# A change to a kernel

A Trainium2 kernel in raw Bass. Each change is traced through the code before it is run; then its result is given, and at the end why.

## The inputs

From the reference program:

~~~python
kernel_name = 'mk_seq_preln_d1_jaxref_r4_3aadac'
_drawn_inputs = setup_inputs
def setup_inputs(seed: int=0):
    np.random.seed(seed)
    _w = jnp.asarray
    def _L0_attn_setup():
        import jax, jax.numpy as jnp
        import numpy as np
        B, S, D = (4, 256, 512)
        H, G = (16, 2)
        HD = D // H
        def rotate_half(x):
            x1, x2 = (x[..., :x.shape[-1] // 2], x[..., x.shape[-1] // 2:])
            return jnp.concatenate([-x2, x1], axis=-1)
        key = jax.random.key(seed)
        ks = jax.random.split(key, 9)
        scale = 0.02
        return {'x': jax.random.normal(ks[0], (B, S, D), jnp.float32), 'wq': jax.random.normal(ks[1], (D, D), jnp.float32) * scale, 'bq': jnp.zeros((D,), jnp.float32), 'wk': jax.random.normal(ks[2], (D, G * HD), jnp.float32) * scale, 'bk': jnp.zeros((G * HD,), jnp.float32), 'wv': jax.random.normal(ks[3], (D, G * HD), jnp.float32) * scale, 'bv': jnp.zeros((G * HD,), jnp.float32), 'wo': jax.random.normal(ks[4], (D, D), jnp.float32) * scale, 'bo': jnp.zeros((D,), jnp.float32)}
    _L0_attn_in = _L0_attn_setup()
    def _L0_ffn_setup():
        import jax, jax.numpy as jnp
        import numpy as np
        E4M3_MAX = 448.0
        def _quant_e4m3(t):
            amax = jnp.max(jnp.abs(t)).astype(jnp.float32)
            scale = jnp.maximum(amax / E4M3_MAX, 1e-12)
            fp8 = (t.astype(jnp.float32) / scale).astype(jnp.float8_e4m3fn)
            return (fp8, scale)
        def _scaled_mm(a_fp8, b_fp8, sa, sb):
            acc = jnp.matmul(a_fp8.astype(jnp.float32), b_fp8.astype(jnp.float32))
            return (acc * (sa * sb)).astype(jnp.bfloat16)
        key = jax.random.key(seed)
        k1, k2 = jax.random.split(key)
        x = jax.random.normal(k1, (4, 512, 512), dtype=jnp.bfloat16)
        weight = (jax.random.normal(k2, (512, 512), dtype=jnp.bfloat16) * 0.02).astype(jnp.bfloat16)
        return {'x': x, 'weight': weight}
    _L0_ffn_in = _L0_ffn_setup()
    _d = {'L0_attn_x': _L0_attn_in['x'], 'L0_attn_wq': _L0_attn_in['wq'], 'L0_attn_bq': _L0_attn_in['bq'], 'L0_attn_wk': _L0_attn_in['wk'], 'L0_attn_bk': _L0_attn_in['bk'], 'L0_attn_wv': _L0_attn_in['wv'], 'L0_attn_bv': _L0_attn_in['bv'], 'L0_attn_wo': _L0_attn_in['wo'], 'L0_attn_bo': _L0_attn_in['bo'], 'L0_ffn_weight': _L0_ffn_in['weight']}
    _x0 = _d['L0_attn_x']
    _d['L0_attn_x'] = jax.random.normal(jax.random.fold_in(jax.random.key(seed), 1), (2, 2048, 512), dtype=_x0.dtype)
    del _x0
    return _d
def setup_inputs(seed=0):
    import zlib
    import numpy as np
    out = dict(_drawn_inputs(seed))
    spreads = {'L0_attn_bq': (0.0, 0.8),
     'L0_attn_bk': (0.0, 0.8),
     'L0_attn_bv': (0.0, 0.1),
     'L0_attn_bo': (0.0, 0.1)}
    factors = {'L0_attn_wq': 8.0, 'L0_attn_wk': 8.0, 'L0_attn_wv': 8.0}
    for name, (base, spread) in spreads.items():
        noise = np.random.default_rng([zlib.crc32(name.encode()), seed]).standard_normal(out[name].shape)
        drawn = base * np.exp(spread * noise) if base else spread * noise
        out[name] = jnp.asarray(drawn.astype(out[name].dtype))
    for name, factor in factors.items():
        out[name] = (out[name] * factor).astype(out[name].dtype)
    return out
~~~

## The kernel

This version passes the check below. Parts that the changes do not touch are left out, as marked.

~~~python
from contextlib import ExitStack, contextmanager
import numpy as np
import concourse.bass as bass
from concourse import mybir
F32 = mybir.dt.float32
F32R = mybir.dt.float32r
BF16 = mybir.dt.bfloat16
U32 = mybir.dt.uint32
ALU = mybir.AluOpType
ACT = mybir.ActivationFunctionType
AX = mybir.AxisListType
ds = bass.ds
P = 128
EPS = 1e-5
E4M3_MAX = 448.0
class Steps:
    def __init__(self, eng, sem):
        self.eng, self.sem, self.base, self.k = eng, sem, 0, 0
    def did(self, ins):
        ins.then_inc(self.sem, 1)
        self.k += 1
    def settle(self):
        self.eng.wait_ge(self.sem, self.base + self.k)
    @contextmanager
    def loop(self, count, per):
        base, k = self.base, self.k
        with self.eng.Fori(0, count) as i:
            self.base, self.k = base + k + i * per, 0
            yield i
            assert self.k == per, (self.k, per)
        self.base, self.k = base, k + count * per
def layer(nc, x, wq, bq, wk, bk, wv, bv, wo, bo, w_ffn, rope_cos, rope_sin, out):
    B, S, D = x.shape
    HD = rope_cos.shape[1]
    H, G = wq.shape[1] // HD, wk.shape[1] // HD
    KC = D // P
    NT = S // P
    T_ALL = B * NT
    QB = 512
    NQ = S // QB
    TQ = QB // P
    HG = H // G
    QUAD = P // HD
    NQUAD = HG // QUAD
    NC = S // P
    SUM = 4
    KVW = 2 * G * HD
    QKW = D + G * HD
    NR = QKW // HD
    SHIFT_ROW = 3 * HD
    SCALE = 1.0 / HD
    M_LIMIT = 40.0
# ... lines 53 to 55 left out
    with ExitStack() as ctx:
        def sb(name, shape, dt):
            return ctx.enter_context(nc.sbuf_tensor(name, shape, dt))
        def psum(name, shape, dt):
            return ctx.enter_context(nc.psum_tensor(name, shape, dt))
        def sem(name):
            return ctx.enter_context(nc.semaphore(name))
        xs = sb("xs", [P, T_ALL, D], F32)
# ... lines 64 to 72 left out
        q_rot = sb("q_rot", [P, G * NT * HG * HD], F32)
# ... lines 74 to 76 left out
        q_split = sb("q_split", [P, 2, QUAD, P], F32)
        q_stack = sb("q_stack", [P, 2, QUAD, QB], F32R)
        work = sb("work", [P, 10240], F32)
        neg_max = sb("neg_max", [P, SHIFT_ROW + 16], F32)
        stats = sb("stats", [P, T_ALL, 6], F32)
# ... lines 82 to 93 left out
        RING = 4
# ... lines 95 to 121 left out
        x_landed = [sem(f"x_landed{c}") for c in range(4)]
        w_landed = sem("w_landed")
# ... lines 124 to 134 left out
        w_stored = sem("w_stored")
        var_ready = sem("var_ready")
        rstd_ready = sem("rstd_ready")
        norm_ready = sem("norm_ready")
# ... lines 139 to 143 left out
        k_copied = sem("k_copied")
        waited = sem("waited")
        k_made = sem("k_made")
        xn_ready = sem("xn_ready")
# ... lines 148 to 150 left out
        proj_read = sem("proj_read")
        qk_ready = sem("qk_ready")
        squared = sem("squared")
        cos_done = sem("cos_done")
        tile_rotated = sem("tile_rotated")
        k_turned = sem("k_turned")
        k_stored = sem("k_stored")
        kv_current = sem("kv_current")
        q_hi = sem("q_hi")
        q_parted = sem("q_parted")
        q_turned = sem("q_turned")
        q_stored = sem("q_stored")
        pre_scores = sem("pre_scores")
        pre_maxed = sem("pre_maxed")
        pre_turned = sem("pre_turned")
        neg_ready = sem("neg_ready")
        rows_ready = sem("rows_ready")
        shift_stored = sem("shift_stored")
        scores_ready = sem("scores_ready")
# ... lines 170 to 177 left out
        att_projected = sem("att_projected")
        res_added = sem("res_added")
        y_amax = sem("y_amax")
        y_amax_all = sem("y_amax_all")
# ... lines 182 to 189 left out
        stats_done = sem("stats_done")
# ... lines 191 to 193 left out
        QUADS = NQ * NQUAD
        BQ = G * QUADS
        BODY = 8
        def exp_no(n, c, s):
            return n * (2 * NC) + (2 * c + s + 1)
        ADDS = 2 * (SUM - 1)
        def adds_no(n, c, s):
            return n * (NC // SUM * ADDS) + (c // SUM * ADDS + 2 * (max(c % SUM, 1) - 1) + s + 1)
        def built(n, b):
            return (n + b) * TQ + (TQ + 1)
        COUNT_AT = [6, 10, 14]
        TURN_AT = [4, 7, 11, 13]
        def flat(a):
            return a.rearrange("p a n -> p (a n)")
        @block.sync
        def _(sp):
            def load_x(b):
                for c in range(4):
                    t = b * NT + c * (NT // 4)
                    sp.dma_start(xs[:, t:t + NT // 4, :], x_t[:, t:t + NT // 4, :]).then_inc(x_landed[c], 16)
            def load_w_in():
                sp.dma_start(w_in[:, :, 0:D], wq.rearrange("(c p) n -> p c n", p=P)).then_inc(w_in_landed, 16)
                sp.dma_start(w_in[:, :, D:D + G * HD], wk.rearrange("(c p) n -> p c n", p=P))\
                    .then_inc(w_in_landed, 16)
                sp.dma_start(w_in[:, :, D + G * HD:D + KVW], wv.rearrange("(c p) n -> p c n", p=P))\
                    .then_inc(w_in_landed, 16)
            load_x(0)
            load_w_in()
            sp.dma_start(b_in[:, 0:D], bq.partition_broadcast(P)).then_inc(w_landed, 16)
            sp.dma_start(b_in[:, D:D + G * HD], bk.partition_broadcast(P)).then_inc(w_landed, 16)
            sp.dma_start(b_in[:, D + G * HD:D + KVW], bv.partition_broadcast(P)).then_inc(w_landed, 16)
            sp.dma_start(b_out[:], bo.partition_broadcast(P)).then_inc(w_landed, 16)
            sp.dma_start(cos_t[:], rope_cos[:, 0:HD // 2].rearrange("(t p) n -> p t n", p=P)).then_inc(w_landed, 16)
            sp.dma_start(sin_t[:], rope_sin.rearrange("(t p) n -> p t n", p=P)).then_inc(w_landed, 16)
            sp.dma_start(w_out[:], wo.rearrange("(c p) n -> p c n", p=P)).then_inc(w_out_landed, 16)
            for c in range(4):
                sp.wait_ge(x_landed[c], 16)
            load_x(1)
            for b in range(1, B):
                sp.wait_ge(att_stored, b * BQ + 2)
                sp.wait_ge(w_in_landed, b * 48)
                load_w_in()
            sp.wait_ge(att_stored, B * BQ + 2)
            sp.dma_start(w_ffn_rows, w_ffn.rearrange("(c p) n -> p c n", p=P)).then_inc(w_ffn_landed, 16)
            with sp.Fori(0, T_ALL // 2) as tp:
                for u in range(2):
                    sp.wait_ge(final_ready, tp * 2 + u + 3)
                    sp.dma_start(out_t[ds(tp * 2 + u, 1)].rearrange("a p d -> (a p) d"),
                                 final[:, u]).then_inc(out_stored[u], 16)
            for u in range(2):
                sp.wait_ge(out_stored[u], 16 + 16 * (T_ALL // 2))
        @block.gpsimd
        def _(pool):
            step = Steps(pool, pool_step)
            step.did(pool.memset(ident[:], 0.0))
            step.did(pool.memset(half[:], -0.5))
            step.did(pool.memset(plus_half[:], 0.5))
            step.settle()
            step.did(pool.affine_select(out=ident[:], in_=ident[:], compare_op=ALU.not_equal, fill=1.0,
                                        base=0, pattern=[[-1, P]], channel_multiplier=1))
            step.settle()
            pool.tensor_copy(ident_bf[:], ident[:]).then_inc(consts_made, 1)
            pool.wait_ge(w_landed, 16 * 6)
            def part(k, tt, start):
                u = tt % 2
                qs = q_split[:, u].rearrange("p h (s r n) -> p h s r n", s=2, r=2)
                q_new = q_rot[:, ds(start, QUAD * HD)].rearrange("p (h n) -> p h n", h=QUAD)[:, :, None, :]\
                    .broadcast_to([P, QUAD, 2, HD])
                pool.wait_ge(q_turned, k * TQ + tt + 1)
                pool.sem_inc(waited, 1)
                pool.tensor_copy(qs[:, :, 0].bitcast(F32R), q_new).then_inc(q_hi, 1)
                pool.wait_ge(q_hi, k * TQ + tt + 1)
                pool.sem_inc(waited, 1)
                pool.tensor_tensor(qs[:, :, 1], q_new, qs[:, :, 0], ALU.subtract).then_inc(q_parted, 1)
            def build(k, f, quad):
                for tt in range(TQ):
                    part(k, tt, (f * TQ + tt) * (HG * HD) + quad * (QUAD * HD))
            with pool.Fori(0, B) as b:
                pool.wait_ge(var_ready, b + 1)
                pool.tensor_tensor(mom[:, 2, ds(b * NT, NT)], mom[:, 1, ds(b * NT, NT)], half[:, 0:NT], ALU.pow)\
                    .then_inc(rstd_ready, 1)
                pool.wait_ge(rstd_ready, b + 1)
                pool.tensor_tensor(mom[:, 7, ds(b * NT, NT)], mom[:, 0, ds(b * NT, NT)],
                                   mom[:, 2, ds(b * NT, NT)], ALU.mult).then_inc(norm_ready, 1)
                with pool.Fori(0, NT // 2) as tp:
                    for u in range(2):
                        t = tp * 2 + u
                        T = b * NT + t
                        pool.wait_ge(xn_ready, T + 1)
                        tile = xs[:, ds(T, 1), :].rearrange("p a d -> p (a d)")
                        pool.tensor_tensor(tile, tile, b_out[:], ALU.add).then_inc(bias_added, 1)
                        pool.wait_ge(qk_ready, T + 1)
                        pool.wait_ge(tile_rotated, T + 1)
                        pool.tensor_tensor(rot_cos[:, u].rearrange("p (h n) -> p h n", n=HD // 2),
                                           qk_raw[:, u].rearrange("p (h n) -> p h n", n=HD // 2),
                                           cos_t[:, ds(t, 1), :].broadcast_to([P, 2 * NR, HD // 2]), ALU.mult)\
                            .then_inc(cos_done, 1)
                pool.wait_ge(norms_ready, b + 1)
                pool.sem_inc(waited, 1)
                pool.partition_all_reduce(bound[:, 2:4], bound[:, 0:2], P, bass.bass_isa.ReduceOp.max)\
                    .then_inc(norms_all, 1)
                pool.wait_ge(norms_all, b + 1)
                pool.tensor_tensor(bound[:, 4:6], bound[:, 2:4], plus_half[:], ALU.pow).then_inc(root_ready, 1)
                build(b * (BQ + 1), 0, 0)
                with pool.Fori(0, G * NQ) as f:
                    for i in range(NQUAD):
                        n = b * BQ + f * NQUAD + i
                        pool.wait_ge(att_stored, n + 1)
                        build(n + b + 1, f if i == 0 else (f + 1) % (G * NQ), 1 - i)
            pool.wait_ge(w_amax, 1)
            pool.partition_all_reduce(sc[:, 1:2], sc[:, 0:1], P, bass.bass_isa.ReduceOp.max)\
                .then_inc(w_amax_all, 1)
            pool.wait_ge(var_ready, B + 1)
            pool.tensor_tensor(mom[:, 2, :], mom[:, 1, :], half[:], ALU.pow).then_inc(rstd_ready, 1)
            pool.wait_ge(y_amax, 1)
            pool.partition_all_reduce(sc[:, 9:10], sc[:, 8:9], P, bass.bass_isa.ReduceOp.max)\
                .then_inc(y_amax_all, 1)
            with pool.Fori(0, T_ALL // 2) as tp:
                for u in range(2):
                    T = tp * 2 + u
                    pool.wait_ge(ffn_scaled, T + 3)
                    pool.wait_ge(out_stored[u], tp * 16 + 16)
                    pool.tensor_tensor(final[:, u], xs[:, ds(T, 1), :].rearrange("p a d -> p (a d)"),
                                       ffn_bf[:, u], ALU.add).then_inc(final_ready, 1)
        @block.vector
        def _(dve):
            step = Steps(dve, dve_step)
            def quantise(us):
                for u in us:
                    step.did(dve.tensor_scalar(y_pow[:, u].bitcast(U32), y[:, u].bitcast(U32), 0x7F800000, None,
                                               ALU.bitwise_and))
                step.settle()
                for u in us:
                    step.did(dve.tensor_scalar(y_pow[:, u], y_pow[:, u], 2.0 ** -6, 1.5 * 2.0 ** 20,
                                               ALU.max, ALU.mult))
                step.settle()
                for u in us:
                    step.did(dve.tensor_tensor(y_sum[:, u], y[:, u], y_pow[:, u], ALU.add))
                step.settle()
                return [dve.tensor_tensor(y_q[:, u], y_sum[:, u], y_pow[:, u], ALU.subtract) for u in us]
            def scales(col):
                step.did(dve.tensor_scalar(sc[:, col + 1:col + 2], sc[:, col:col + 1], 1.0 / E4M3_MAX, 1e-12,
                                           ALU.mult, ALU.max))
                step.settle()
                step.did(dve.reciprocal(sc[:, col + 2:col + 3], sc[:, col + 1:col + 2]))
                step.settle()
            def moments(first, n):
                st = lambda k: stats[:, ds(first, n), k:k + 1].rearrange("p t a -> p (t a)")
                m = lambda k: mom[:, k, ds(first, n)]
                step.did(dve.tensor_tensor(m(0), st(1), st(4), ALU.add))
                step.did(dve.tensor_tensor(m(3), st(1), st(4), ALU.subtract))
                step.did(dve.tensor_tensor(m(4), st(2), st(5), ALU.add))
                step.settle()
                step.did(dve.tensor_scalar(m(0), m(0), -0.5, None, ALU.mult))
                step.did(dve.tensor_tensor(m(5), m(3), m(3), ALU.mult))
                step.did(dve.tensor_scalar(m(4), m(4), 1.0 / D, EPS, ALU.mult, ALU.add))
                step.settle()
                return dve.scalar_tensor_tensor(out=m(1), in0=m(5), scalar=0.25, in1=m(4),
                                                op0=ALU.mult, op1=ALU.add)
# ... lines 353 to 361 left out
            step.did(dve.memset(one_row[:], 0.0))
            step.settle()
            step.did(dve.memset(one_row[SHIFT_ROW:SHIFT_ROW + 1, :], 1.0))
            def attention(b, general):
                def find_maxima(p, through):
                    for c in range(NC):
                        for s in range(2):
                            dve.wait_ge(pre_scores, exp_no(p, c, s))
                            top = tops[:, s * 1024:s * 1024 + 1024]
                            if c == 0:
                                dve.wait_ge(adds_done, ADDS + through * (NC // SUM * ADDS))
                                dve.tensor_copy(top, S_ps[s][:]).then_inc(pre_maxed, 1)
                            else:
                                dve.wait_ge(pre_maxed, exp_no(p, c - 1, s))
                                dve.tensor_tensor(top, S_ps[s][:], top, ALU.max).then_inc(pre_maxed, 1)
                    dve.wait_ge(pre_turned, p + 1)
                    for s in range(2):
                        dve.tensor_reduce(neg_max[:, SHIFT_ROW + 8 * s:SHIFT_ROW + 8 * s + 8],
                                          S_ps[s][:].rearrange("p (e n) -> p e n", e=8), AX.X, ALU.max,
                                          negate=True).then_inc(neg_ready, 1)
                def normalise(n, i, place):
                    dve.wait_ge(acc_ready, n + 2)
                    dve.wait_ge(q_parted, (n + b) * TQ + 2 * TQ)
                    dve.reciprocal(place, den_ps[:]).then_inc(recip_done, 1)
                    dve.wait_ge(recip_done, n + 1)
                    dve.tensor_tensor(place, acc_pair[:, i * QB:(i + 1) * QB], place, ALU.mult)\
                        .then_inc(att_stored, 1)
                with dve.Fori(0, G) as g:
                    gg = b * G + g
                    if general:
                        find_maxima(gg * (QUADS + 1), gg * QUADS)
                    with dve.Fori(0, NQ) as qb:
                        for i in range(NQUAD):
                            n = gg * QUADS + qb * NQUAD + i
                            place = lambda k: q_rot[:, ds(((g * NQ + qb) * NQUAD + k) * QB, QB)]
                            for c in range(NC):
                                if c % SUM == 0:
                                    continue
                                for s in range(2):
# ... lines 401 to 403 left out
                                    if c % SUM == 1:
                                        if e == 1:
                                            dve.wait_ge(acc_ready, n + 1)
                                        else:
                                            dve.wait_ge(sums_used, n * (NC // SUM - 1) + max(e - 1, 0) + 1)
                                        a = expo[:, (2 * (c - 1) + s) % (2 * RING)]
                                    else:
                                        dve.wait_ge(adds_done, ADDS + adds_no(n, c - 1, s))
                                        a = add
                                    dve.tensor_tensor(add, a, expo[:, (2 * c + s) % (2 * RING)], ALU.add)\
                                        .then_inc(adds_done, 1)
                                if i == 1 and c == 1:
                                    normalise(n - 1, 0, place(0))
                            if general:
                                find_maxima(n + gg + 1, n + 1)
                            if i == 1:
                                normalise(n, 1, place(1))
            BATCH = 6 + 1 + 7 * NT + 5
            def twice(a, h):
                return a[:, :, None, :].broadcast_to([P, h, 2, HD])
            heads = lambda a: a.rearrange("p (h n) -> p h n", n=HD)
            with step.loop(B, BATCH) as b:
                for c in range(4):
                    dve.wait_ge(x_landed[c], b * 16 + 16)
                    dve.sem_inc(waited, 1)
                    with dve.Fori(c * (NT // 4), (c + 1) * (NT // 4)) as t:
                        dve.bn_stats(stats[:, ds(b * NT + t, 1), :].rearrange("p a k -> p (a k)"),
                                     xs[:, ds(b * NT + t, 1), :].rearrange("p a d -> p (a d)"))\
                            .then_inc(stats_done, 1)
                dve.wait_ge(stats_done, b * NT + NT)
                moments(b * NT, NT).then_inc(var_ready, 1)
                step.did(dve.memset(norm2_max[:], 0.0))
                step.settle()
                dve.sem_inc(waited, 1)
                dve.wait_ge(w_landed, 16 * 6)
                def add_bias(tt, t, T):
                    u = tt % 2
                    dve.wait_ge(projected, T + 3)
                    dve.tensor_tensor(qk_raw[:, u], proj_ps[u][:, 0:QKW], b_in[:, 0:QKW], ALU.add)\
                        .then_inc(qk_ready, 1)
                    dve.tensor_tensor(v_all[:, ds(t, 1), :].rearrange("p a n -> p (a n)"),
                                      proj_ps[u][:, QKW:D + KVW], b_in[:, QKW:D + KVW], ALU.add)\
                        .then_inc(proj_read, 1)
                def rotate(tt, t, T):
                    u = tt % 2
                    q = heads(qk_raw[:, u])
                    dve.wait_ge(qk_ready, T + 1)
                    for s in range(2):
                        h0, h1 = s * (HD // 2), (1 - s) * (HD // 2)
                        sin_b = sin_t[:, ds(t, 1), h0:h0 + HD // 2].broadcast_to([P, NR, HD // 2])
                        step.did(dve.tensor_tensor(heads(rot_sin)[:, :, h0:h0 + HD // 2],
                                                   q[:, :, h1:h1 + HD // 2], sin_b, ALU.mult))
                    dve.wait_ge(squared, T + 1)
                    step.did(dve.tensor_reduce(norm2[:, 0:NR], heads(squares[:, u]), AX.X, ALU.add))
                    step.settle()
                    step.did(dve.tensor_tensor(norm2_max[:], norm2_max[:], norm2[:, 0:NR], ALU.max))
                    dve.wait_ge(cos_done, T + 1)
                    k_new = rot_sin[:, D:QKW]
                    step.did(dve.tensor_tensor(k_new, rot_cos[:, u, D:QKW], rot_sin[:, D:QKW], ALU.add))
                    step.did(dve.tensor_tensor(
                        q_rot[:].rearrange("p (g t n) -> p g t n", g=G, t=NT)[:, :, ds(t, 1), :]
                        .rearrange("p g a n -> p g (a n)"),
                        rot_cos[:, u, 0:D].rearrange("p (g n) -> p g n", g=G),
                        rot_sin[:, 0:D].rearrange("p (g n) -> p g n", g=G), ALU.add))
                    step.settle()
                    ks = k_split[:, ds(t, 1)].rearrange("p a g (r s n) -> p (a g) r s n", r=2, s=2)
                    step.did(dve.tensor_copy(ks[:, :, :, 0, :].bitcast(F32R), twice(heads(k_new), G)))
                    step.settle()
                    dve.tensor_tensor(ks[:, :, :, 1, :], twice(heads(k_new), G), ks[:, :, :, 0, :],
                                      ALU.subtract).then_inc(tile_rotated, 1)
                    dve.wait_ge(tile_rotated, T + 3)
                with step.loop(NT // BODY, BODY * 7) as tb:
                    at = lambda tt: (tt, tb * BODY + tt, b * NT + tb * BODY + tt)
                    add_bias(*at(0))
                    for tt in range(1, BODY):
                        add_bias(*at(tt))
                        rotate(*at(tt - 1))
                    rotate(*at(BODY - 1))
                step.settle()
                step.did(dve.tensor_reduce(bound[:, 0:1], norm2_max[:, 0:H], AX.X, ALU.max))
                step.settle()
                dve.tensor_reduce(bound[:, 1:2], norm2_max[:, H:NR], AX.X, ALU.max).then_inc(norms_ready, 1)
                dve.wait_ge(root_ready, b + 1)
                step.did(dve.scalar_tensor_tensor(out=bound[:, 6:7], in0=bound[:, 4:5], scalar=1.001 * SCALE,
                                                  in1=bound[:, 5:6], op0=ALU.mult, op1=ALU.mult))
                step.settle()
                step.did(dve.tensor_scalar(bound[:, 7:8], bound[:, 6:7], M_LIMIT, None, ALU.is_le))
                step.did(dve.tensor_scalar(bound[:, 8:9], bound[:, 6:7], M_LIMIT, -1.0, ALU.min, ALU.mult))
                step.settle()
                step.did(dve.tensor_tensor(shift[:], bound[:, 7:8], bound[:, 8:9], ALU.mult))
                step.settle()
                dve.tensor_copy(small[:], bound[0:1, 7:8]).then_inc(bound_ready, 1)
                dve.wait_ge(bound_ready, b + 1)
                dve.sem_inc(waited, 1)
                general = dve.value_load(small[0:1, 0:1], min_val=0, max_val=1) < 1
                with dve.If(general):
                    attention(b, True)
                with dve.Else():
                    attention(b, False)
                    dve.sem_inc(pre_maxed, G * (QUADS + 1) * 2 * NC)
                    dve.sem_inc(neg_ready, G * (QUADS + 1) * 2)
                with dve.Fori(0, NT // 2) as tp:
                    for u in range(2):
                        T = b * NT + tp * 2 + u
                        tile = lambda: xs[:, ds(T, 1), :].rearrange("p a d -> p (a d)")
                        dve.wait_ge(att_projected, T + 3)
                        dve.wait_ge(bias_added, T + 1)
                        dve.tensor_tensor(tile(), X_ps[u][:], tile(), ALU.add).then_inc(res_added, 1)
                        dve.wait_ge(res_added, T + 3)
                        dve.bn_stats(stats[:, ds(T, 1), :].rearrange("p a k -> p (a k)"), tile()).then_inc(stats2_done, 1)
                        dve.tensor_reduce(amax[:, 0, ds(T, 1)], tile(), AX.X, ALU.max).then_inc(stats2_done, 1)
                        dve.tensor_reduce(amax[:, 1, ds(T, 1)], tile(), AX.X, ALU.min).then_inc(stats2_done, 1)
            dve.wait_ge(w_ffn_landed, 16)
            dve.tensor_reduce(sc[:, 0:1], w_ffn_rows.rearrange("p c n -> p (c n)"), AX.X, ALU.max,
                              apply_absolute_value=True).then_inc(w_amax, 1)
            dve.wait_ge(stats2_done, 3 * T_ALL)
            moments(0, T_ALL).then_inc(var_ready, 1)
            dve.wait_ge(var_ready, B + 1)
            for k in range(2):
                step.did(dve.tensor_tensor(amax[:, k, :], amax[:, k, :], mom[:, 0, :], ALU.add))
            dve.wait_ge(rstd_ready, B + 1)
            step.settle()
            for k in range(2):
                step.did(dve.tensor_tensor(amax[:, k, :], amax[:, k, :], mom[:, 2, :], ALU.mult))
            step.settle()
            dve.tensor_reduce(sc[:, 8:9], amax[:].rearrange("p k t -> p (k t)"), AX.X, ALU.max,
                              apply_absolute_value=True).then_inc(y_amax, 1)
            dve.wait_ge(w_amax_all, 1)
            scales(1)
            for c in range(0, KC, 2):
                for u in range(2):
                    step.did(dve.tensor_scalar(y[:, u], w_ffn_rows[:, c + u, :], sc[:, 3:4], None, ALU.mult))
                step.settle()
                if c:
                    dve.wait_ge(w_turned, c)
# ... lines 539 to 544 left out
            step.did(dve.tensor_scalar(mom[:, 6, :], mom[:, 2, :], sc[:, 11:12], None, ALU.mult))
            step.settle()
            dve.tensor_tensor(mom[:, 5, :], mom[:, 0, :], mom[:, 6, :], ALU.mult).then_inc(scale_ready, 1)
            dve.wait_ge(w_turned, KC)
# ... lines 549 to 555 left out
        def _(act):
            act.wait_ge(proj_read, 1)
            act.activation(spare[:, 31:32], spare[:, 0:1], ACT.Exp).then_inc(act_step, 1)
            def store_queries(k, tt, i):
                act.wait_ge(q_turned, k + 3)
                act.activation(q_stack[:, i, :, tt * P:(tt + 1) * P],
                               turn_ps[:].rearrange("p (h n) -> p h n", h=QUAD), ACT.Copy).then_inc(q_stored, 1)
            def attention(b, general):
                def store_shift(p, i):
                    act.wait_ge(rows_ready, p + 1)
                    for s in range(2):
                        act.activation(
                            flat(q_stack[SHIFT_ROW:SHIFT_ROW + 1, i, 2 * s:2 * s + 2, :]),
                            S_ps[s][SHIFT_ROW:SHIFT_ROW + 1, :], ACT.Copy).then_inc(shift_stored, 1)
                with act.Fori(0, G) as g:
# ... lines 571 to 579 left out
                    act.wait_ge(proj_read, (b + 1) * NT + 2)
                    act.activation(v_cur[:], v_all[:, :, ds(g * HD, HD)], ACT.Copy).then_inc(kv_current, 1)
                    if general:
                        store_shift(gg * (QUADS + 1), 0)
                    with act.Fori(0, NQ) as qb:
                        for i in range(NQUAD):
                            n = gg * QUADS + qb * NQUAD + i
                            for c in range(NC):
# ... lines 588 to 593 left out
                                if c in TURN_AT:
                                    tt = TURN_AT.index(c)
                                    store_queries((n + b + 1) * TQ + tt, tt, 1 - i)
                            if general:
                                store_shift(n + gg + 1, 1 - i)
            with act.Fori(0, B) as b:
                def normed(tt, T):
                    u = tt % 2
                    act.wait_ge(xn_turned, T + 1)
                    act.activation(xn[:, u], xs[:, ds(T, 1), :].rearrange("p a d -> p (a d)"), ACT.Identity,
                                   bias=mom[:, 7, ds(T, 1)], scale=mom[:, 2, ds(T, 1)]).then_inc(xn_ready, 1)
                def store_turned(tt, T):
                    u = tt % 2
                    act.wait_ge(xn_turned, T + 3)
                    act.wait_ge(projected, T + 1)
                    act.activation(xnt[:, u].rearrange("p k n -> p (k n)"), S_ps[0][:, u * D:(u + 1) * D],
                                   ACT.Copy).then_inc(xnt_stored, 1)
                def square(tt, T):
                    act.wait_ge(qk_ready, T + 1)
                    act.wait_ge(tile_rotated, T + 1)
                    act.activation(squares[:, tt % 2], qk_raw[:, tt % 2], ACT.Square).then_inc(squared, 1)
                with act.Fori(0, NT // BODY) as tb:
                    at = lambda tt: (tt, b * NT + tb * BODY + tt)
                    act.wait_ge(norm_ready, b + 1)
                    act.wait_ge(att_stored, b * BQ + 2)
                    act.wait_ge(res_added, b * NT + 1)
                    normed(*at(0))
                    for tt in range(1, BODY):
                        normed(*at(tt))
                        store_turned(*at(tt - 1))
                        if tt >= 2:
                            square(*at(tt - 2))
                    store_turned(*at(BODY - 1))
                    square(*at(BODY - 2))
                    square(*at(BODY - 1))
                for r in range(4):
                    act.wait_ge(k_turned, b * 4 + r + 1)
                    act.activation(
                        k_stack[:, :, r * QB:(r + 1) * QB].rearrange("p g (t n) -> p t g n", t=4),
                        S_ps[r % 2][:].rearrange("p (t g n) -> p t g n", t=4, g=G), ACT.Copy)\
                        .then_inc(k_stored, 1)
                for tt in range(TQ):
                    store_queries(b * (BQ + 1) * TQ + tt, tt, 0)
                act.wait_ge(k_stored, b * 4 + 6)
                act.wait_ge(bound_ready, b + 1)
                act.sem_inc(waited, 1)
                general = act.value_load(small[0:1, 0:1], min_val=0, max_val=1) < 1
                with act.If(general):
                    attention(b, True)
                with act.Else():
                    attention(b, False)
                    act.sem_inc(k_made, G)
                    act.sem_inc(shift_stored, G * (QUADS + 1) * 2)
                act.wait_ge(att_stored, (b + 1) * BQ + 2)
                with act.Fori(0, NQ) as qb:
                    for tt in range(TQ):
                        T = b * NT + qb * TQ + tt
# ... lines 651 to 662 left out
            with act.Fori(0, T_ALL // BODY) as tb:
                def normed2(tt):
                    T, u = tb * BODY + tt, tt % 2
                    act.wait_ge(y_ready, T + 1)
                    act.activation(y[:, u], xs[:, ds(T, 1), :].rearrange("p a d -> p (a d)"), ACT.Identity,
                                   bias=mom[:, 5, ds(T, 1)], scale=mom[:, 6, ds(T, 1)]).then_inc(y_normed, 1)
                def product(tt):
                    T, u = tb * BODY + tt, tt % 2
                    act.wait_ge(y_turned, T + 3)
                    act.activation(y_t[:, u].rearrange("p k n -> p (k n)"), S_ps[u][:].bitcast(BF16)[:, 0:D],
                                   ACT.Copy).then_inc(yt_stored, 1)
                    act.wait_ge(ffn_done, T + 1)
                    act.wait_ge(final_ready, T + 1)
                    act.activation(ffn_bf[:, u], X_ps[u][:], ACT.Copy, scale=sc[:, 12:13]).then_inc(ffn_scaled, 1)
# ... lines 677 to 686 left out
        def _(pe):
            def attention(b, general):
                def scores_of(s, i, c, rows):
                    for j in range(2):
                        mm = pe.matmul(S_ps[s][:, j * QB:(j + 1) * QB], k_stack[0:rows, 0, c * P:(c + 1) * P],
                                       q_stack[0:rows, i, 2 * s + j, :], start=True, stop=True)
                    return mm
                def find_maxima(p, i):
                    for c in range(NC):
                        for s in range(2):
                            if c:
                                pe.wait_ge(pre_maxed, exp_no(p, c - 1, s))
                            scores_of(s, i, c, SHIFT_ROW).then_inc(pre_scores, 1)
                    pe.wait_ge(pre_maxed, exp_no(p, NC - 1, 1))
                    for e in range(16):
                        mm = pe.transpose(S_ps[e // 8][:, e % 8 * P:(e % 8 + 1) * P],
                                          tops[:, e * P:(e + 1) * P], ident[:])
                    mm.then_inc(pre_turned, 1)
                    pe.wait_ge(neg_ready, p * 2 + 2)
                    for e in range(16):
                        mm = pe.transpose(S_ps[e // 8][0:SHIFT_ROW + 1, e % 8 * P:(e % 8 + 1) * P],
                                          neg_max[:, e:e + SHIFT_ROW + 1], ident[:])
                    mm.then_inc(rows_ready, 1)
                    pe.wait_ge(shift_stored, p * 2 + 2)
                def score(n, i, c, s):
                    pe.wait_ge(exp_done, exp_no(n, c, s))
                    scores_of(s, i, c, P).then_inc(scores_ready, 1)
                def weigh(n, i, c):
                    pe.wait_ge(exp_done, exp_no(n, c, 1) + 2)
                    if c == 0:
                        pe.wait_ge(att_stored, n + 1)
                    for j in range(QUAD):
                        mm = pe.matmul(acc_pair[j * HD:(j + 1) * HD, i * QB:(i + 1) * QB], v_cur[:, c, :],
                                       expo[:, (2 * c + j // 2) % (2 * RING), j % 2 * QB:(j % 2 + 1) * QB],
                                       start=(c == 0), stop=(c == NC - 1), tile_position=(0, j * HD))
                    mm.then_inc(pv_done, 1)
                def count(n, e):
                    pe.wait_ge(adds_done, ADDS + adds_no(n, e * SUM + SUM - 1, 1))
                    if e == 0:
                        pe.wait_ge(att_stored, n + 2)
                    for j in range(QUAD):
                        mm = pe.matmul(den_ps[j * HD:(j + 1) * HD, :], ones[:], sums[e % 2][:, j * QB:(j + 1) * QB],
                                       start=(e == 0), stop=(e == NC // SUM - 1), tile_position=(0, j * HD))
                    return mm
                with pe.Fori(0, G) as g:
# ... lines 732 to 736 left out
                    if general:
                        pe.wait_ge(exp_done, exp_no(first, 0, 1))
                        pe.sem_inc(waited, 1)
                        pe.wait_ge(k_made, gg + 1)
                        find_maxima(gg * (QUADS + 1), 0)
                    for s in range(2):
                        score(first, 0, 0, s)
                    with pe.Fori(0, NQ) as qb:
                        for i in range(NQUAD):
                            n = first + qb * NQUAD + i
                            for c in range(1, NC):
                                score(n, i, c, 0)
                                if c >= 2:
                                    weigh(n, i, c - 2)
                                score(n, i, c, 1)
                                if c in COUNT_AT:
                                    count(n, COUNT_AT.index(c)).then_inc(sums_used, 1)
                                if c in TURN_AT:
                                    tt = TURN_AT.index(c)
                                    turn_queries((n + b + 1) * TQ + tt, tt)
                            pe.wait_ge(q_stored, built(n + 1, b))
                            if general:
                                pe.wait_ge(exp_done, exp_no(n, NC - 1, 1) + 2)
                                pe.sem_inc(waited, 1)
                                find_maxima(n + gg + 1, 1 - i)
                            score(n + 1, 1 - i, 0, 0)
                            weigh(n, i, NC - 2)
                            score(n + 1, 1 - i, 0, 1)
                            weigh(n, i, NC - 1)
                            count(n, NC // SUM - 1).then_inc(acc_ready, 1)
            def turn_queries(k, tt):
                pe.wait_ge(q_parted, k + 1)
                pe.wait_ge(q_stored, k + 1)
                for h in range(QUAD):
                    mm = pe.transpose(turn_ps[:, h * P:(h + 1) * P], q_split[:, tt % 2, h, :], ident[:])
                mm.then_inc(q_turned, 1)
            pe.wait_ge(consts_made, 1)
            with pe.Fori(0, B) as b:
                def turn(tt, T):
                    u = tt % 2
                    pe.wait_ge(xn_ready, T + 1)
                    pe.wait_ge(xnt_stored, T + 1)
                    for k in range(KC):
                        mm = pe.transpose(S_ps[0][:, u * D + k * P:u * D + (k + 1) * P],
                                          xn[:, u, k * P:(k + 1) * P], ident[:])
                    mm.then_inc(xn_turned, 1)
                def project(tt, T):
                    u = tt % 2
                    pe.wait_ge(xnt_stored, T + 3)
                    pe.wait_ge(proj_read, T + 1)
                    for k in range(KC):
                        pe.matmul(proj_ps[u][:, 0:D], xnt[:, u, k, :], w_in[:, k, 0:D],
                                  start=(k == 0), stop=(k == KC - 1))
                        mm = pe.matmul(proj_ps[u][:, D:D + KVW], xnt[:, u, k, :], w_in[:, k, D:D + KVW],
                                       start=(k == 0), stop=(k == KC - 1))
                    mm.then_inc(projected, 1)
                pe.wait_ge(w_in_landed, (b + 1) * 48)
                pe.sem_inc(waited, 1)
                with pe.Fori(0, NT // BODY) as tb:
                    at = lambda tt: (tt, b * NT + tb * BODY + tt)
                    turn(*at(0))
# ... lines 798 to 801 left out
                pe.wait_ge(tile_rotated, (b + 1) * NT + 2)
                pe.sem_inc(waited, 1)
                for r in range(4):
                    pe.wait_ge(k_stored, b * 4 + r + 1)
                    for t in range(4):
                        for g in range(G):
                            e = t * G + g
                            mm = pe.transpose(S_ps[r % 2][:, e * P:(e + 1) * P], k_split[:, 4 * r + t, g, :],
                                              ident[:])
                    mm.then_inc(k_turned, 1)
                for tt in range(TQ):
                    turn_queries(b * (BQ + 1) * TQ + tt, tt)
                pe.wait_ge(bound_ready, b + 1)
                pe.sem_inc(waited, 1)
                general = pe.value_load(small[0:1, 0:1], min_val=0, max_val=1) < 1
                with pe.If(general):
                    attention(b, True)
                with pe.Else():
                    attention(b, False)
                    pe.sem_inc(pre_scores, G * (QUADS + 1) * 2 * NC)
                    pe.sem_inc(pre_turned, G * (QUADS + 1))
                    pe.sem_inc(rows_ready, G * (QUADS + 1))
                pe.wait_ge(w_out_landed, 16)
                with pe.Fori(0, NT // 2) as tp:
                    for u in range(2):
                        T = b * NT + tp * 2 + u
                        pe.wait_ge(att_copied, T + 1)
                        pe.wait_ge(res_added, T + 1)
                        for k in range(KC):
                            mm = pe.matmul(X_ps[u][:], att_tile[:, u, k, :], w_out[:, k, :],
# ... lines 832 to 842 left out
            with pe.Fori(0, T_ALL // 2) as tp:
                for u in range(2):
                    T = tp * 2 + u
# ... lines 846 to 856 left out
def kernel(**inputs):
# ... lines 858 to 868 left out
    args = [nc.dram_tensor(n, a.shape, mybir.dt.from_np(a.dtype), kind="ExternalInput").ap()
            for n, a in arrays.items()]
    shape = arrays["L0_attn_x"].shape
    result = nc.dram_tensor("result", shape, F32, kind="ExternalOutput").ap()
# ... lines 873 to 876 left out
~~~

## The check

Each version is built for the chip and then run in the instruction-level simulator with its race detector on. The run must end, and the outputs must be finite and agree with the reference within bounds. A version can fail by a data race, a semaphore race, a deadlock, NaN or inf, wrong values, a read of memory that it has not written, or a refusal by the build. The simulator fills memory that was never written with NaN and refuses most reads of bytes that still belong to an earlier tile.

## Change 1, to the kernel above

~~~diff
--- before.py
+++ after.py
@@ -157,6 +157,7 @@
         k_stored = sem("k_stored")
         kv_current = sem("kv_current")
         q_hi = sem("q_hi")
+        q_first_parted = sem("q_first_parted")
         q_parted = sem("q_parted")
         q_turned = sem("q_turned")
         q_stored = sem("q_stored")
@@ -254,20 +255,20 @@
             step.settle()
             pool.tensor_copy(ident_bf[:], ident[:]).then_inc(consts_made, 1)
             pool.wait_ge(w_landed, 16 * 6)
-            def part(k, tt, start):
+            def part(n, b, tt, start):
                 u = tt % 2
                 qs = q_split[:, u].rearrange("p h (s r n) -> p h s r n", s=2, r=2)
                 q_new = q_rot[:, ds(start, QUAD * HD)].rearrange("p (h n) -> p h n", h=QUAD)[:, :, None, :]\
                     .broadcast_to([P, QUAD, 2, HD])
-                pool.wait_ge(q_turned, k * TQ + tt + 1)
+                pool.wait_ge(q_turned, (n + b + 1) * TQ + tt + 1)
                 pool.sem_inc(waited, 1)
                 pool.tensor_copy(qs[:, :, 0].bitcast(F32R), q_new).then_inc(q_hi, 1)
-                pool.wait_ge(q_hi, k * TQ + tt + 1)
+                pool.wait_ge(q_hi, n * TQ + tt + 1)
                 pool.sem_inc(waited, 1)
                 pool.tensor_tensor(qs[:, :, 1], q_new, qs[:, :, 0], ALU.subtract).then_inc(q_parted, 1)
-            def build(k, f, quad):
+            def build(n, b, f, quad):
                 for tt in range(TQ):
-                    part(k, tt, (f * TQ + tt) * (HG * HD) + quad * (QUAD * HD))
+                    part(n, b, tt, (f * TQ + tt) * (HG * HD) + quad * (QUAD * HD))
             with pool.Fori(0, B) as b:
                 pool.wait_ge(var_ready, b + 1)
                 pool.tensor_tensor(mom[:, 2, ds(b * NT, NT)], mom[:, 1, ds(b * NT, NT)], half[:, 0:NT], ALU.pow)\
@@ -294,16 +295,15 @@
                     .then_inc(norms_all, 1)
                 pool.wait_ge(norms_all, b + 1)
                 pool.tensor_tensor(bound[:, 4:6], bound[:, 2:4], plus_half[:], ALU.pow).then_inc(root_ready, 1)
-                build(b * (BQ + 1), 0, 0)
                 with pool.Fori(0, G * NQ) as f:
                     for i in range(NQUAD):
                         n = b * BQ + f * NQUAD + i
                         pool.wait_ge(att_stored, n + 1)
-                        build(n + b + 1, f if i == 0 else (f + 1) % (G * NQ), 1 - i)
+                        build(n, b, f if i == 0 else (f + 1) % (G * NQ), 1 - i)
             pool.wait_ge(w_amax, 1)
             pool.partition_all_reduce(sc[:, 1:2], sc[:, 0:1], P, bass.bass_isa.ReduceOp.max)\
                 .then_inc(w_amax_all, 1)
-            pool.wait_ge(var_ready, B + 1)
+            pool.wait_ge(var_ready, B + 2)
             pool.tensor_tensor(mom[:, 2, :], mom[:, 1, :], half[:], ALU.pow).then_inc(rstd_ready, 1)
             pool.wait_ge(y_amax, 1)
             pool.partition_all_reduce(sc[:, 9:10], sc[:, 8:9], P, bass.bass_isa.ReduceOp.max)\
@@ -381,7 +381,7 @@
                                           negate=True).then_inc(neg_ready, 1)
                 def normalise(n, i, place):
                     dve.wait_ge(acc_ready, n + 2)
-                    dve.wait_ge(q_parted, (n + b) * TQ + 2 * TQ)
+                    dve.wait_ge(q_parted, (n + 1) * TQ)
                     dve.reciprocal(place, den_ps[:]).then_inc(recip_done, 1)
                     dve.wait_ge(recip_done, n + 1)
                     dve.tensor_tensor(place, acc_pair[:, i * QB:(i + 1) * QB], place, ALU.mult)\
@@ -418,24 +418,26 @@
                                 find_maxima(n + gg + 1, n + 1)
                             if i == 1:
                                 normalise(n, 1, place(1))
-            BATCH = 6 + 1 + 7 * NT + 5
+            BATCH = 6 + 1 + 7 * NT + 5 + TQ
             def twice(a, h):
                 return a[:, :, None, :].broadcast_to([P, h, 2, HD])
             heads = lambda a: a.rearrange("p (h n) -> p h n", n=HD)
+            def take_stats(T):
+                dve.bn_stats(stats[:, ds(T, 1), :].rearrange("p a k -> p (a k)"),
+                             xs[:, ds(T, 1), :].rearrange("p a d -> p (a d)")).then_inc(stats_done, 1)
+            for c in range(4):
+                dve.wait_ge(x_landed[c], 16)
+                with dve.Fori(c * (NT // 4), (c + 1) * (NT // 4)) as t:
+                    take_stats(t)
+            dve.wait_ge(stats_done, NT)
+            moments(0, NT).then_inc(var_ready, 1)
+            dve.wait_ge(w_landed, 16 * 6)
+            for c in range(4):
+                dve.wait_ge(x_landed[c], B * 16)
             with step.loop(B, BATCH) as b:
-                for c in range(4):
-                    dve.wait_ge(x_landed[c], b * 16 + 16)
-                    dve.sem_inc(waited, 1)
-                    with dve.Fori(c * (NT // 4), (c + 1) * (NT // 4)) as t:
-                        dve.bn_stats(stats[:, ds(b * NT + t, 1), :].rearrange("p a k -> p (a k)"),
-                                     xs[:, ds(b * NT + t, 1), :].rearrange("p a d -> p (a d)"))\
-                            .then_inc(stats_done, 1)
-                dve.wait_ge(stats_done, b * NT + NT)
-                moments(b * NT, NT).then_inc(var_ready, 1)
                 step.did(dve.memset(norm2_max[:], 0.0))
                 step.settle()
                 dve.sem_inc(waited, 1)
-                dve.wait_ge(w_landed, 16 * 6)
                 def add_bias(tt, t, T):
                     u = tt % 2
                     dve.wait_ge(projected, T + 3)
@@ -471,6 +473,7 @@
                     step.settle()
                     dve.tensor_tensor(ks[:, :, :, 1, :], twice(heads(k_new), G), ks[:, :, :, 0, :],
                                       ALU.subtract).then_inc(tile_rotated, 1)
+                    take_stats((T + NT) % T_ALL)
                     dve.wait_ge(tile_rotated, T + 3)
                 with step.loop(NT // BODY, BODY * 7) as tb:
                     at = lambda tt: (tt, tb * BODY + tt, b * NT + tb * BODY + tt)
@@ -483,6 +486,16 @@
                 step.did(dve.tensor_reduce(bound[:, 0:1], norm2_max[:, 0:H], AX.X, ALU.max))
                 step.settle()
                 dve.tensor_reduce(bound[:, 1:2], norm2_max[:, H:NR], AX.X, ALU.max).then_inc(norms_ready, 1)
+                for tt in range(TQ):
+                    qs = q_split[:, tt % 2].rearrange("p h (s r n) -> p h s r n", s=2, r=2)
+                    q_new = twice(heads(q_rot[:, tt * (HG * HD):tt * (HG * HD) + QUAD * HD]), QUAD)
+                    dve.wait_ge(q_turned, (b * (BQ + 1)) * TQ + tt + 1)
+                    step.did(dve.tensor_copy(qs[:, :, 0].bitcast(F32R), q_new))
+                    step.settle()
+                    dve.tensor_tensor(qs[:, :, 1], q_new, qs[:, :, 0], ALU.subtract).then_inc(q_first_parted, 1)
+                dve.wait_ge(stats_done, (b + 2) * NT)
+                dve.sem_inc(waited, 1)
+                moments((b * NT + NT) % T_ALL, NT).then_inc(var_ready, 1)
                 dve.wait_ge(root_ready, b + 1)
                 step.did(dve.scalar_tensor_tensor(out=bound[:, 6:7], in0=bound[:, 4:5], scalar=1.001 * SCALE,
                                                   in1=bound[:, 5:6], op0=ALU.mult, op1=ALU.mult))
@@ -517,8 +530,9 @@
             dve.tensor_reduce(sc[:, 0:1], w_ffn_rows.rearrange("p c n -> p (c n)"), AX.X, ALU.max,
                               apply_absolute_value=True).then_inc(w_amax, 1)
             dve.wait_ge(stats2_done, 3 * T_ALL)
+            dve.wait_ge(stats_done, (B + 1) * NT)
             moments(0, T_ALL).then_inc(var_ready, 1)
-            dve.wait_ge(var_ready, B + 1)
+            dve.wait_ge(var_ready, B + 2)
             for k in range(2):
                 step.did(dve.tensor_tensor(amax[:, k, :], amax[:, k, :], mom[:, 0, :], ALU.add))
             dve.wait_ge(rstd_ready, B + 1)
@@ -616,7 +630,7 @@
                     at = lambda tt: (tt, b * NT + tb * BODY + tt)
                     act.wait_ge(norm_ready, b + 1)
                     act.wait_ge(att_stored, b * BQ + 2)
-                    act.wait_ge(res_added, b * NT + 1)
+                    act.wait_ge(res_added, b * NT + 2)
                     normed(*at(0))
                     for tt in range(1, BODY):
                         normed(*at(tt))
@@ -753,6 +767,7 @@
                                     count(n, COUNT_AT.index(c)).then_inc(sums_used, 1)
                                 if c in TURN_AT:
                                     tt = TURN_AT.index(c)
+                                    pe.wait_ge(q_parted, n * TQ + tt + 1)
                                     turn_queries((n + b + 1) * TQ + tt, tt)
                             pe.wait_ge(q_stored, built(n + 1, b))
                             if general:
@@ -765,7 +780,6 @@
                             weigh(n, i, NC - 1)
                             count(n, NC // SUM - 1).then_inc(acc_ready, 1)
             def turn_queries(k, tt):
-                pe.wait_ge(q_parted, k + 1)
                 pe.wait_ge(q_stored, k + 1)
                 for h in range(QUAD):
                     mm = pe.transpose(turn_ps[:, h * P:(h + 1) * P], q_split[:, tt % 2, h, :], ident[:])
@@ -810,6 +824,7 @@
                                               ident[:])
                     mm.then_inc(k_turned, 1)
                 for tt in range(TQ):
+                    pe.wait_ge(q_first_parted, b * TQ + tt + 1)
                     turn_queries(b * (BQ + 1) * TQ + tt, tt)
                 pe.wait_ge(bound_ready, b + 1)
                 pe.sem_inc(waited, 1)
~~~

### Trace

1. The diff, hunk by hunk.
   - A new semaphore, `q_first_parted`.
   - Pool's `part` and `build` take `(n, b)`. `q_hi` and `q_parted` then count `n*TQ+tt`, while the `q_turned` target stays at `(n+b+1)*TQ+tt+1`.
   - Pool drops `build(b*(BQ+1), 0, 0)`, and its final wait becomes `var_ready` `B+2`.
   - `normalise` waits `q_parted` `(n+1)*TQ`.
   - DVE: `BATCH` gains `TQ`. Batch 0's stats and moments, the `w_landed` wait and the full `x_landed` wait are hoisted before the loop.
   - `rotate` gains `take_stats((T+NT)%T_ALL)`, touching `xs`, `stats` and `stats_done`.
   - After `norms_ready`, DVE builds the first query split (`q_split`, `q_rot`) and then the next batch's moments (`mom`).
   - The DVE tail waits `stats_done` `(B+1)*NT` and `var_ready` `B+2`.
   - ACT waits `res_added` `b*NT+2`.
   - PE: the `q_parted` wait moves to the `TURN_AT` site, and the first turns wait on `q_first_parted`.

2. Constants: B=2, NT=16, T_ALL=32, TQ=4, G=2, NQ=4, HG=8, HD=32, QUAD=4, NQUAD=2, QUADS=8, BQ=16.

3. Does the step count still equal `BATCH`? `moments` has 3+3=6 and the memset 1. `rotate` has 2+1+1+1+1+1=7 for each of 16 tiles. The bound part has 1+1+2+1=5. The new loop has one `step.did` for each of four tt. The total is 6+1+112+5+4=128, which is the new `BATCH`. The hoisted `moments` runs outside the loop, and `base, k = self.base, self.k` carries its six. The assertion holds.

4. `var_ready` and `stats_done`. The hoist gives `stats_done` 16 and `var_ready` 1. Each batch adds 16 and 1. At b=0 the wait `(b+2)*NT` is 32, met by 16+16. At b=1 it is 48, met exactly. The tail wait `(B+1)*NT`=48 is met. `var_ready` is 2 after batch 0, 3 after batch 1 and 4 after the last `moments`, and both tail waits ask for 4. Pool's `var_ready` `b+1` is 1 at b=0 and 2 at b=1, where 2 is batch 1's moments. `rstd_ready` still gets B+1 increments. Nothing waits for a missing increment.

5. Which data do the moved stats see? At b=0, T=0..15 gives index 16..31, batch 1's raw `xs`. Those bytes landed because DVE waits `x_landed[c]` at `B*16`=32 before the loop. Pool's bias add on these tiles waits `xn_ready`, which comes after `norm_ready`, after `var_ready` 2, after these reads. At b=1 the index is 0..15, batch 0 after the residual. Is the wrong content written into `stats` that the final moments use? The earlier `bn_stats` after `res_added` read the same final tile, so the second write stores the same values. No printed line changes batch 0's `xs` in batch 1: Pool's add there has T=16..31, and so does the residual.

6. Is rewriting `stats[:, T]` at b=1 ordered after batch 0's second `bn_stats`? Both are DVE instructions. The Trainium skill's PSUM page calls the VectorE queue strict FIFO, but its VectorE page warns that the pipeline is no visibility fence without a wait. Here DVE waits many times in between on increments of later DVE instructions, for example `dve.wait_ge(res_added, T + 3)` on the next tile and `step.settle()` after the memset. For tile 15 the memset's settle is that wait. The last read of `stats` has both `stats2_done` 96 and `stats_done` 48 behind it. The hazard closes.

7. `mom` overwrites. At b=0, `moments` writes columns 16..31, while batch 0's readers use 0..15. At b=1, `(16+16)%32`=0, so columns 0..15 of rows 0, 1, 3, 4, 5 are rewritten. Their earlier readers were Pool's two ops of batch 0. Those precede `norm_ready`, then `xn_ready`, `projected` and DVE's `add_bias`. Rows 2 and 7, which ACT reads, are not written by `moments`. The final `moments` rewrites all columns after further DVE waits. The slice start takes only 0 and 16, so a width of 16 stays inside 32.

8. Does ACT now start batch 1 too soon? Previously `var_ready` for batch 1 came after DVE's residual work, and now it comes before attention. The replacement is `res_added` `b*NT+2`. DVE's own `wait_ge(res_added, T + 3)` just after the increment for T shows a starting credit of 2. The target at b=1 is 18, meaning all 16 adds of batch 0, and at b=0 it is 2, already credited. Each add waits on `att_projected`, so PE's reads of `att_tile` are finished too. The old value 17 would have allowed one missing add, so the extra one fits the lost ordering. Pool reaching batch 1 early only touches `mom` columns 16..31 before it waits `xn_ready`.

9. The first query split on DVE.
   - Shape and place: the slice `tt*256 : tt*256+128` is Pool's old start for f=0, quad=0. `twice(..., QUAD)` gives [P,4,2,32], the shape of `qs[:, :, 0]`. Copying to F32R in SBUF on DVE is the form used for `k_split`. The subtraction has SBUF inputs that both start at partition 0.
   - Source: the `q_rot` writes were settled in `rotate`.
   - High half before low half: `step.settle()` stands between them.
   - Slot reuse: `q_turned` carries credit 2, since ACT waits `k + 3` for turn k. DVE waits k+1, so turn k-2 has finished. At b=0, tt=2 waits for 3, turn 0 done, slot 0 free. At b=1, k=68 waits for 69, turn 66 done, which was Pool's last use of slot 0. Pool's write reaches DVE through `q_parted`, PE and `q_turned`.

10. Does PE wait for the right writer? First turns: `q_first_parted` `b*TQ+tt+1` is 1..4, then 5..8, with four increments per batch. Later turns: Pool increments `q_parted` four times per n, and PE waits `n*TQ+tt+1`. At n=0 that is 1..4, and at n=31 it is 125..128. `q_hi` follows the same count. Pool's total is 32*4=128. The wait taken out of `turn_queries` is replaced at both call sites.

11. Pool's first write after DVE's: n=0, tt=0 waits `q_turned` 5, turns 0, 1, 2 done. Slot 0 was last filled by DVE for turn 2, so it is free. tt=1 waits 6, turn 3 done. For b=1, n=16, the target is 73, turn 70 done, again the batch's third first turn. The mix of writers is ordered.

12. Do `normalise` writes overtake `q_rot` reads? Block f spans 1024 columns and holds both quads. `normalise(n-1, 0, place(0))`, called at n odd, waits `n*TQ`, so builds 0..n-1 are done, including quad 1 of f. The old count (n+b+1)*TQ less the b+1 first builds is the same. DVE's own reads of block 0 lie before `bound_ready`, with later DVE waits between them and the overwrite. At n=31 the wait is 128, exactly the total.

13. Can the new DVE waits form a cycle? DVE at tt=2 needs turn 0. PE reaches it after the `k_split` transposes, which need `tile_rotated` (already given) and `k_stored` from ACT. ACT then runs `store_queries`, which needs only `q_turned`. Pool in this window needs only `norms_ready`, already incremented. After the four splits, `stats_done` needs only DVE's own instructions, and `root_ready` comes from Pool without `q_turned`. No cycle appears.

14. `attention` and `kernel` are partly left out, as are the credits and aliases. The printed waits fix the credits used here, and `stats`, `q_split` and `q_rot` are separate allocations.

15. Weighing: no count, slot or value fault was found. The riskiest new access is DVE's write to `q_split` beside Pool's writes. It is closed by `dve.wait_ge(q_turned, (b * (BQ + 1)) * TQ + tt + 1)` on one side and Pool's unchanged `q_turned` target on the other. A smaller risk is the register modulo used as a slice start of width NT, whose real values are in range. The forecast is that the changed version passes.

Verdict before the run: it passes the check (chance of passing: 83 in 100).

### Result

The version passed the check.

## Why change 1 passed

A near version failed with a data race:

~~~text
RaceCondition: Single-core race (core 0)
WRITE(work) without proper synchronization with prior op READ(work) which is PE instruction #2869, but this WRITE is only synchronized with PE instructions through #2868.
Prior Instruction I-7377 :  PE Matmult wait:S[res_added]>=R[PE_tmp_7373] out=[dt.float32@den_ps_set:[[512, 128], [1, 512]]] in=[dt.float32@w_out_set:[[2048, 128], [1, 512]], dt.float32@work_set+512:[[10240, 128], [1, 128]]] start_tensor_calc=True stop_tensor_calc=False tile_size=(128, 128) tile_position=(0, 0) 
[cut]
~~~

From that version to this one:

~~~diff
--- before.py
+++ after.py
@@ -631,5 +631,5 @@
                     act.wait_ge(norm_ready, b + 1)
                     act.wait_ge(att_stored, b * BQ + 2)
-                    act.wait_ge(res_added, b * NT + 1)
+                    act.wait_ge(res_added, b * NT + 2)
                     normed(*at(0))
                     for tt in range(1, BODY):
~~~

The easiest place to break is among ACT's first writes for batch 1. Before the change, `norm_ready` `b + 1` depended on DVE's batch 1 `moments`. Those followed the residual loop with its `dve.wait_ge(res_added, T + 3)`, so every batch 0 add had completed and the looser `b * NT + 1` did no harm. Now those moments run before batch 0's attention, so `act.wait_ge(res_added, b * NT + 2)` must carry the order.

The DVE wait shows a credit of 2. At b=1, 18 therefore means all 16 adds, while 17 means only 15. Each add waits on `att_projected`, so 18 also means that PE has finished reading every `att_tile`.

The near version's message fits. The unprotected read of `work`, at offset 512, is a PE matmul that waits on `res_added`, has `start_tensor_calc=True` and reads `w_out_set`. That is the first projection matmul of a tile, likely tile 15 (offset 512 is the slot of an odd tile if `att_tile` starts at offset 0 of `work`). PE is synchronised only through #2868 and the read is #2869, one tile short. The message is cut before the writer. It is likely ACT's `xn` write in `normed`; the placement of `xn` and `att_tile` in `work` is not printed.

The deciding rule comes from the message and code: a write must be ordered after earlier reads of the same bytes.

On a chip. No chip run of this version is shown, and a pass in the simulator leaves that open.

The trace in hindsight. The forecast was right. Step 8 decided it: it found the ordering lost when `var_ready` moved ahead of attention, and counted that 17 allows one missing add.

Step 7 is false in "Their earlier readers were Pool's two ops of batch 0": those two ops read rows 0 and 1 (and 2), while rows 3, 4 and 5 are read by DVE's own `moments`, with DVE waits in between.

The pass settles, for the simulator, the `q_split` hand-over in steps 9 to 11 and the `q_rot` overwrite in step 12. Step 14 names the left-out credits and aliases; the message confirms that a PE operand read beside `w_out` lies in `work`.

To carry over. When work that produces a semaphore is moved earlier in a kernel with reused buffers, list the later waits that relied on its old place. Recount each remaining target with its starting credit, so that it covers the last reader.
